# A change to a kernel

A Trainium2 kernel in raw Bass. Each change is traced through the code before it is run; then its result is given, and at the end why.

## The inputs

From the reference program:

~~~python
kernel_name = 'mk_hybrid_d1_jaxref_r8_8e816c'
~~~

The reference program's inputs, by name, type and shape:

~~~text
L0_attn_a_x: float32 [16, 256, 128]
L0_attn_a_Wq: float32 [128, 128]
L0_attn_a_bq: float32 [128]
L0_attn_a_Wk: float32 [128, 128]
L0_attn_a_bk: float32 [128]
L0_attn_a_Wv: float32 [128, 128]
L0_attn_a_bv: float32 [128]
L0_attn_a_Wo: float32 [128, 128]
L0_attn_a_bo: float32 [128]
L0_attn_a_W1: float32 [128, 512]
L0_attn_a_b1: float32 [512]
L0_attn_a_W2: float32 [512, 128]
L0_attn_a_b2: float32 [128]
L0_attn_a_g1: float32 [128]
L0_attn_a_beta1: float32 [128]
L0_attn_a_g2: float32 [128]
L0_attn_a_beta2: float32 [128]
L0_attn_b_Wq: float32 [128, 1024]
L0_attn_b_bq: float32 [1024]
L0_attn_b_Wk: float32 [128, 1024]
L0_attn_b_bk: float32 [1024]
L0_attn_b_Wv: float32 [128, 1024]
L0_attn_b_bv: float32 [1024]
L0_attn_b_Wo: float32 [1024, 128]
L0_attn_b_bo: float32 [128]
L0_ffn_Wqkv: float32 [384, 128]
L0_ffn_bqkv: float32 [384]
L0_ffn_Wo: float32 [128, 128]
L0_ffn_bo: float32 [128]
L0_ffn_g1: float32 [128]
L0_ffn_be1: float32 [128]
L0_ffn_g2: float32 [128]
L0_ffn_be2: float32 [128]
L0_ffn_Wg: float32 [8, 128]
L0_ffn_W1: float32 [8, 128, 512]
L0_ffn_b1: float32 [8, 512]
L0_ffn_W2: float32 [8, 512, 128]
L0_ffn_b2: float32 [8, 128]
~~~

## The kernel

This version passes the check below. Parts that the changes do not touch are left out, as marked.

~~~python
from contextlib import ExitStack
import numpy as np
import concourse.bass as bass
from concourse import mybir
F32 = mybir.dt.float32
I32 = mybir.dt.int32
U32 = mybir.dt.uint32
ALU = mybir.AluOpType
ACT = mybir.ActivationFunctionType
AX = mybir.AxisListType
P = 128
D = 128
S, B = 16, 256
T = S * B
NT = T // P
PAIRS = NT // 2
HA = 16
HM, DM = 4, 32
HB, DB = 16, 64
F = 512
FC = F // P
E = 8
ET = (T + E * (P - 1)) // P
EW = F + F + D
# ... lines 25 to 27 left out
PAY = 2 * D + 1
HAT = 0.125
ROW = 1.0 / (D * HAT)
EPS = 1e-5
NOWHERE = 1 << 20
GUARD_RUN = 4
PAYS = 5
# ... lines 35 to 47 left out
def after(eng, sem, count):
    if not (isinstance(count, int) and count <= 0):
        eng.wait_ge(sem, count)
def build(nc, A, out):
    ctx = ExitStack()
    with ctx:
        def sb(name, shape, dt=F32):
            return ctx.enter_context(nc.sbuf_tensor(name, shape, dt))
        def sem(name):
            return ctx.enter_context(nc.semaphore(name))
        bank = [ctx.enter_context(nc.psum_tensor(f"bank{b}", [P, 512], F32)) for b in range(4)]
        wide = ctx.enter_context(nc.psum_tensor("wide", [P, 2048], F32))
        bank += [wide[:, 512 * b:512 * (b + 1)] for b in range(4)]
        x1_dram = nc.dram_tensor("x1_dram", [T, D], F32)
        x2_dram = nc.dram_tensor("x2_dram", [T, D], F32)
# ... lines 63 to 73 left out
        minus4, eps4 = sb("minus4", [P, 4]), sb("eps4", [P, 4])
        mvs, nmean, var_m = sb("mvs", [P, 3, 4, 2]), sb("nmean", [P, 3, 4]), sb("var_m", [P, 3, 4])
# ... lines 76 to 101 left out
        g2f, b2f = sb("g2f", [P, D]), sb("b2f", [P, D])
# ... lines 103 to 108 left out
        we = sb("we", [P, E, EW])
# ... lines 110 to 113 left out
        xa = sb("xa", [P, NT, D])
# ... lines 115 to 118 left out
        rstd = sb("rstd", [P, 3, 6])
        shift = sb("shift", [P, 3, 4])
# ... lines 121 to 159 left out
        rows_e = sb("rows_e", [P, E * F])
        hid_f = sb("hid_f", [P, 2048])
        def parts(whole, *shapes):
# ... lines 163 to 172 left out
            assert at <= whole.shape[1], at
            return cut
        HALF = 3 * HB * DB
        wa_raw, wa1_raw, wf_raw, wf_t, wfo_raw, row_a2, fold_a = parts(
            early[:, HALF:], (3 * D,), (F,), (3, D), (3 * D,), (D,), (D + F + D,), (P,))
# ... lines 178 to 184 stand in the diff
        hid, = parts(hid_f, (2, FC, 2 * P))
        k_x, p_t = parts(early, (3, HM, 2 * P), (3, 4, 2 * HM, 32))
        _, q_s, p_c, s16, v_m = parts(late, (2 * P,), (3, 2 * P), (3, 2 * P), (3, 2 * HM, 16), (6, 2, P))
        zt_m, zg_t = zt[:, :, :, :].rearrange("p c n t -> p (c n) t"), z0[:, :, :, :].rearrange("p c n t -> p c (n t)")
        we_t, passed, rows_m, rows_c, ends_m = parts(late, (3, EW), (ET, 1 + E), (ET, E), (ET, E), (E, E))
        pay, = parts(rows_e, (PAYS, 2, PAY))
        zs, = parts(rows_e, (ZS, PAY))
        hid_e, = parts(hid_f, (3, FC, P))
# ... lines 193 to 199 left out
        def on(engine):
            def add(f):
                programs[engine].append(f)
                return f
            return add
        @on("gpsimd")
        def _(pool):
# ... lines 207 to 212 left out
            nc.gpsimd.memset(minus4[:, :], -1.0)
            nc.gpsimd.memset(eps4[:, :], EPS)
# ... lines 215 to 220 left out
            def select(out_, in_, pattern, base, mult, op, fill):
                return nc.gpsimd.affine_select(out=out_, in_=in_, compare_op=op, fill=fill, base=base,
                                               pattern=pattern, channel_multiplier=mult)
            select(ident[:, :], zero[:, 0:P], [[-1, P]], 0, 1, ALU.not_equal, 1.0).then_inc(const_step, 1)
            pool.wait_ge(const_step, 6)
            nc.gpsimd.tensor_scalar(centre[:, :], ident[:, :], 1.0, -1.0 / D, ALU.mult, ALU.add).then_inc(eyes_made, 1)
# ... lines 227 to 232 left out
            nc.gpsimd.tensor_scalar(rooms_up[:, :], rooms[:, :], 1.0, (1.0 - P) / 2, ALU.mult, ALU.add).then_inc(const_step, 1)
# ... lines 234 to 251 left out
        w_o_in = sem("w_o_in")
# ... lines 253 to 263 left out
        loads_a = [(row_a2[:, 0:D], row(a["bo"])), (row_a2[:, D:D + F], row(a["b1"])), (row_a2[:, D + F:], row(a["b2"])),
                   (wa_o[:, :], a["Wo"]), (wa1_raw[:, :], a["W1"]),
                   (wa2[:, :, :], a["W2"].rearrange("(c p) d -> p c d", p=P)),
# ... lines 267 to 275 stand in the diff
        loads_o += [(we[:, e, F:2 * F].rearrange("p (c d) -> p c d", c=FC),
                     f["W2"][e].rearrange("(c p) d -> p c d", p=P)) for e in range(E)]
        loads_o += [(bias_b[8 * m:8 * m + 8, :], b[v].rearrange("(c p) -> c p", p=P))
                    for m, v in enumerate(("bq", "bk", "bv"))]
        loads_o += [(bo[:, :], row(b["bo"]).to_broadcast([P, D])),
                    (wb_o[:, :, :], b["Wo"].rearrange("(c p) d -> p c d", p=P))]
        @on("sync")
        def _(sp):
            xs = a["x"].rearrange("s (h p) d -> p (s h) d", p=P)
            for n, (lo, hi) in enumerate(X_PARTS):
                sp.dma_start(xa[:, lo:hi, :], xs[:, lo:hi, :]).then_inc(x_back[n], 16)
# ... lines 287 to 290 left out
            for dst, src in loads_o:
                sp.dma_start(dst, src).then_inc(w_o_in, 16)
# ... lines 293 to 300 left out
        hat_kept = sem("hat_kept")
# ... lines 302 to 309 left out
        def folds(dve):
# ... lines 311 to 314 left out
            nc.vector.tensor_scalar(fold_a[:, :], centre[:, :], col[:, 0:1], col16[:, 1:2], ALU.mult, ALU.add)
            nc.vector.tensor_scalar(fold_f[:, :], centre[:, :], col[:, 2:3], col16[:, 3:4], ALU.mult,
                                    ALU.add).then_inc(folds_made, 1)
            nc.vector.tensor_reduce(out=pmask[:, :], in_=blk16.rearrange("p (q two c) -> p two q c", q=4, two=2)[:, :, :, 0],
                                    axis=AX.X, op=ALU.add).then_inc(fold_step, 1)
            nc.vector.memset(v_r[:, :, :, P:P + 1], 1.0).then_inc(ones_col, 1)
            nc.vector.tensor_reduce(out=b_low[:, :], in_=reached[:, :], axis=AX.X, op=ALU.add).then_inc(fold_step, 1)
# ... lines 322 to 324 left out
            nc.vector.tensor_scalar(token[:, :], token_f[:, :], b_low[:, 0:1], None, ALU.add).then_inc(tokens_made, 1)
        HAT_BANK, HAT_BANK_B = (4, 5), (6, 7)
        def hat(width, lhsT, rhs, bias, dst, **kw):
            return dict(width=width, parts=[(0, width, [(lhsT, rhs)] + ([(spread[:, :], bias)] if bias is not None else []))],
                        dst=dst, **kw)
        hats_a = [hat(3 * D, centre[:, :], wa_raw[:, :], row_a[:, :], wa_qkv[:, :]),
                  hat(D, centre[:, :], ident[:, :], row_a2[:, 0:D], ra0[:, :]),
                  hat(F, fold_a[:, :], wa1_raw[:, :], row_a2[:, D:D + F], wa1[:, :]),
                  hat(D, fold_a[:, :], ident[:, :], row_a2[:, D + F:], ra1[:, :])]
        N_A = len(hats_a)
        turned = [dict(width=3 * D, turns=[(n * D, wf_raw[:, n, :], ident[:, :]) for n in range(3)], dst=wf_t[:, :]),
                  dict(width=D, turns=[(0, wfo_raw[:, :], ident[:, :])], dst=wf_o[:, :]),
                  dict(width=E, turns=[(0, wg_raw[:, :], ident[0:E, 0:E])], dst=wg_t[:, :])]
# ... lines 338 to 345 stand in the diff
                           dst=cols_b[:, :, :].rearrange("p m c -> p (m c)")))
        hats_b = [dict(width=4 * P, dst=wb_t[:, m, c:c + 4, :], cols=cols_b[:, m, c:c + 4],
                        parts=[(n * P, P, [(wb_raw[:, m, (c + n) * P:(c + n + 1) * P], centre[:, :])])
                               for n in range(4)]) for m in range(3) for c in (0, 4)]
        N_T = N_A + len(hats_f) + len(hats_b)
# ... lines 351 to 353 left out
        for h0 in (0, 1, 8, 9):
            lo = DB * (h0 % 2)
            hats_b.append(dict(width=4 * P, dst=vo[:, h0:h0 + 7:2, :], scale=DB ** -0.5,
                               parts=[(n * P, P, [(wb_t[lo:lo + DB, 2, h0 // 2 + n, :], wb_o[lo:lo + DB, h0 // 2 + n, :])])
                                      for n in range(4)]))
# ... lines 359 to 364 stand in the diff
                to = hat_bank(n)
                after(pe, hat_kept, max(n - 1, job.get("after", 0)))
# ... lines 367 to 372 left out
        def with_bias(job):
            return "rows" in job or "cols" in job
        def hat_copies(eng, jobs, first, of_vector=False):
            for n, job in enumerate(jobs, first):
                if with_bias(job) != of_vector:
                    continue
                eng.wait_ge(hat_done, n + 1)
                after(eng, hat_kept, n)
                src = hat_bank(n)[:, 0:job["width"]]
                dst = job["dst"]
                def shaped(x):
                    return x.rearrange("p (n d) -> p n d", n=dst.shape[1]) if len(dst.shape) == 3 else x
                if "rows" in job:
                    copy = nc.vector.scalar_tensor_tensor(out=dst, in0=shaped(job["rows"]), scalar=ROW, in1=shaped(src),
                                                          op0=ALU.mult, op1=ALU.add)
                elif "cols" in job:
                    copy = nc.vector.tensor_tensor(dst, shaped(src), job["cols"].unsqueeze(2).to_broadcast([P, 4, P]),
                                                   ALU.add)
                else:
                    copy = nc.scalar.activation(dst, shaped(src), ACT.Copy, scale=job.get("scale", 1.0))
                copy.then_inc(hat_kept, 1)
# ... lines 394 to 400 left out
        def _(act):
            hat_copies(act, hats_a[:1], 0)
        def later_hats(body_no):
            return slice(body_no, body_no + 1) if isinstance(body_no, int) and 1 <= body_no < N_A else slice(0, 0)
        def tile(x, n):
            return x[:, bass.ds(n, 1), :].rearrange("p a d -> p (a d)")
        def both(x, n):
            return x[:, bass.ds(n * 2, 2), :]
# ... lines 409 to 412 left out
        def roots(pool, slot, body_no, lo, hi, made, step, rstd_made):
# ... lines 414 to 418 left out
            nc.gpsimd.tensor_tensor(spread_m[:, slot, 0, w], st[:, w, 2], st[:, w, 5], ALU.add).then_inc(step, 1)
            pool.wait_ge(step, body_no * 4 + 1)
            nc.gpsimd.tensor_tensor(mean[:, slot, :, w], both_m[:, slot, :, w], minus_half[:, :, w], ALU.mult)
            nc.gpsimd.tensor_scalar(spread_m[:, slot, 1, w], spread_m[:, slot, 0, w], 1.0 / D, EPS, ALU.mult,
                                    ALU.add).then_inc(step, 1)
            pool.wait_ge(step, body_no * 4 + 2)
            nc.gpsimd.tensor_tensor(spread_m[:, slot, 0, w], mean[:, slot, 1, w], mean[:, slot, 1, w],
                                    ALU.mult).then_inc(step, 1)
            pool.wait_ge(step, body_no * 4 + 3)
            nc.gpsimd.tensor_tensor(spread_m[:, slot, 0, w], spread_m[:, slot, 0, w], spread_m[:, slot, 1, w],
                                    ALU.add).then_inc(step, 1)
            pool.wait_ge(step, body_no * 4 + 4)
# ... lines 431 to 435 left out
        a_s = {n: sem("a_" + n) for n in (
# ... lines 437 to 453 left out
        def _(pe):
            g = a_s
            pe.wait_ge(hat_kept, 1)
            def body(i, s, has, lap):
# ... lines 458 to 460 left out
                if isinstance(i, int) and 3 <= i <= 5:
                    pe.wait_ge(hat_kept, min(i - 1, N_A) if i < 4 else N_A)
# ... lines 463 to 519 left out
                if has(5):
# ... lines 521 to 529 left out
                    last.then_inc(g["w2"], 1)
# ... lines 531 to 537 left out
        def _(act):
            g = a_s
            def body(i, s, has, lap):
# ... lines 541 to 547 left out
                if has(1):
                    act.wait_ge(g["kv_rows"], i)
                    rows = KV[:, :].rearrange("p (t n) -> p t n", t=2)
                    nc.scalar.activation(exp_k[:, l, :, :], rows[:, :, 0:P], ACT.Exp, bias=minus1[:, 0:1])
                    nc.scalar.activation(v_r[:, l, :, 0:P], rows[:, :, P:2 * P], ACT.Copy).then_inc(g["v"], 1)
# ... lines 553 to 569 left out
        def _(dve):
            g = a_s
            def body(i, s, has, lap):
                c, l = s % 2, (s - 1) % 2
                if has(6):
                    w2 = w2_bank(i - 6)
                    dve.wait_ge(g["w2"], i - 5)
# ... lines 577 to 586 left out
                if has(2):
                    dve.wait_ge(g["sums"], i - 1)
                    nc.vector.tensor_tensor(kv[:, c, 0, :], QM[:, 256:256 + P], blk8[:, :], ALU.mult)
                    nc.vector.tensor_scalar(kv[:, c, 1, :], blk8[:, :], QM[:, 256 + P:256 + P + 1], None,
                                            ALU.mult).then_inc(g["masked"], 1)
# ... lines 592 to 595 left out
                if has(0) or has(6):
                    dve.wait_ge(g["rstd"], i + 1)
# ... lines 598 to 607 left out
                if has(6):
# ... lines 609 to 611 left out
                    for t in range(2):
                        last = nc.vector.scalar_tensor_tensor(out=xout[:, c, t, :], in0=tmp[:, c, t, :],
                                                              scalar=rstd[:, c, 2 + t:3 + t], in1=xres[:, c, t, :],
                                                              op0=ALU.mult, op1=ALU.add)
                    last.then_inc(g["x1"], 1)
                if has(1):
                    dve.wait_ge(g["v"], i)
                    rows = KV[:, :].rearrange("p (t n) -> p t n", t=2)
                    nc.vector.scalar_tensor_tensor(out=k_r[:, l, :, :], in0=exp_k[:, l, :, :], scalar=1.0,
                                                   in1=rows[:, :, 0:P], op0=ALU.min, op1=ALU.max)
# ... lines 622 to 624 left out
                if has(2):
# ... lines 626 to 628 left out
                    nc.vector.tensor_tensor(att_t[:, c, :], ND[:, 0:256], den[:, c, :], ALU.mult).then_inc(g["att_t"], 1)
# ... lines 630 to 634 left out
                if isinstance(i, int) and i == 0:
                    folds(dve)
            dve.wait_ge(stats_init, 1)
            pipeline(dve, PAIRS, A_DEPTH, 2, body, A_FIRST)
        @on("gpsimd")
        def _(pool):
            g = a_s
            def body(i, s, has, lap):
                c = s % 2
                if has(0) or has(6):
                    made = [(g["stats2"], i - 5)] * has(6) + [(g["stats0"], i + 1)] * has(0)
                    roots(pool, c, i, 0, 4, made, g["step"], g["rstd"])
                if has(3):
                    roots(pool, c, i - 3, 4, 6, [(g["stats1"], i - 2)], g["step1"], g["rstd1"])
                if has(5):
                    if isinstance(i, int) and i == 5:
                        pool.wait_ge(w_a_in, 16 * len(loads_a))
                    after(pool, g["x1"], i - 6)
                    nc.gpsimd.tensor_tensor(xres[:, (s - 5) % 2, :, :], both(xa, i - 5), b2a[:, :].unsqueeze(1).to_broadcast([P, 2, D]),
                                            ALU.add).then_inc(g["xres"], 1)
            pipeline(pool, PAIRS, A_DEPTH, 2, body, A_FIRST)
        @on("sync")
        def _(sp):
            g = a_s
            rows = x1_dram[:, :].rearrange("(h p s) d -> p h s d", p=P, s=S)
            def body(i, s, has, lap):
                if has(6):
                    sp.wait_ge(g["x1"], i - 5)
                    sp.dma_start(rows[:, :, bass.ds(i - 6, 1), :].rearrange("p h a d -> p h (a d)"),
# ... lines 664 to 671 stand in the diff
            pe.wait_ge(a_s["tmp"], PAIRS - 1)
            pe.wait_ge(a_s["z1"], PAIRS)
# ... lines 674 to 686 stand in the diff
        m_s = {k: sem("m_" + k) for k in (
            "stats0", "stats1", "agg0", "agg1", "step", "rstd", "shift", "z0", "z1", "turned0", "turned1", "zt0", "zt1",
            "qv", "kk", "q", "k", "kd", "v", "s", "own", "max", "centred", "exp", "sum", "prob", "p_c", "att", "att_t", "wo",
            "wo_kept", "gate", "gate_read", "best", "seen", "gone0", "hot", "rank", "placed", "pos", "pay_x")}
        p_in = [sem(f"m_p_in{k}") for k in range(3)]
        sorted_ = [sem(f"m_sorted{k}") for k in range(PAYS)]
        wb_in = sem("wb_in")
# ... lines 694 to 699 stand in the diff
        def clear_k(pool, sem_, count):
# ... lines 701 to 707 stand in the diff
            @on("sync")
            def _(sp):
                g = m_s
                for sem_, count in stored_before:
                    sp.wait_ge(sem_, count)
                rows = src_dram[:, :].rearrange("(t p) d -> p t d", p=P)
                for k, (lo, hi) in enumerate(G_PARTS):
                    sp.dma_start(xa[:, lo:hi, :], rows[:, lo:hi, :]).then_inc(x_back[k], 16)
# ... lines 716 to 725 left out
                pipeline(sp, PAIRS, 1, 1, body, PAIRS)
            @on("tensor")
            def _(pe):
                g = m_s
                def body(i, s, has, lap):
# ... lines 731 to 790 left out
                    if has(6):
                        p = i - 6
                        pe.wait_ge(g["z1"], o + p + 1)
                        pe.wait_ge(g["zt0"], o + min(i + 1, PAIRS))
                        after(pe, g["zt1"], o + p)
                        for t in range(2):
                            last = nc.tensor.transpose(TT[:, 256 + t * P:256 + (t + 1) * P], pay[:, p % PAYS, t, 0:D], ident[:, :])
                        last.then_inc(g["turned1"], 1)
                    if has(4):
# ... lines 800 to 803 left out
                        for t in range(2):
                            for h in range(HM):
                                last = nc.tensor.matmul(AV[DM * h:DM * (h + 1), t * P:(t + 1) * P],
# ... lines 807 to 815 stand in the diff
                pipeline(pe, PAIRS, 9, 1, body, PAIRS)
                pe.wait_ge(g["placed"], o + PAIRS)
                nc.tensor.matmul(RB[:, 0:E], ones[:, :], gone[:, LAST, 1, :], start=True, stop=False)
                nc.tensor.matmul(RB[:, 0:E], ones[:, :], hot[:, LAST, 1, :], start=False, stop=True).then_inc(totals, 1)
            @on("scalar")
            def _(act):
                g = m_s
                def body(i, s, has, lap):
# ... lines 824 to 842 left out
                    if has(7):
                        p = i - 7
                        c, c3 = p % PAYS, p % 3
                        act.wait_ge(g["shift"], ob + p + 10)
                        if p >= PAYS:
                            act.wait_ge(sorted_[c], uses(p, PAYS, 32) - 32)
                        for t in range(2):
                            last = nc.scalar.activation(pay[:, c, t, 0:D], tmp[:, c3, t, :], ACT.Identity,
                                                        bias=shift[:, c3, 2 + t:3 + t], scale=rstd[:, c3, 2 + t:3 + t])
# ... lines 852 to 862 left out
                    if has(0):
                        act.wait_ge(g["shift"], ob + i + 1)
                        after(act, g["turned0"], o + i - 2)
                        for t in range(2):
                            last = nc.scalar.activation(z1[:, i % 3, t, :], tile(xa, i * 2 + t), ACT.Identity,
                                                        bias=shift[:, i % 3, t:t + 1], scale=rstd[:, i % 3, t:t + 1])
# ... lines 869 to 874 left out
                    if has(1):
# ... lines 876 to 881 left out
                            rows_h = slice(DM * h, DM * (h + 1))
                            last = nc.scalar.activation(k_x[rows_h, c, h, :], KB[rows_h, 0:256], ACT.Copy)
# ... lines 884 to 889 stand in the diff
                def body(i, s, has, lap):
                    scores = SB[:, 0:2 * HM * 32].rearrange("p (g two k) -> p g two k", two=2, k=16)
                    logits = GB[:, 0:2 * E].rearrange("p (t e) -> p t e", t=2)
                    weight = rank_w[:, :].unsqueeze(1).to_broadcast([P, 2, E])
                    if has(13):
                        p = i - 13
                        dve.wait_ge(g["best"], 2 * (o + p) + 2)
                        nc.vector.tensor_tensor(hot[:, p % 3, :, :], weight, best[:, :].unsqueeze(2).to_broadcast([P, 2, E]),
                                                ALU.is_equal).then_inc(g["gone0"], 1)
                    if has(8):
                        c = (i - 8) % 3
                        dve.wait_ge(g["sum"], 3 * (o + i - 8) + 2)
                        nc.vector.tensor_tensor(inv2[:, c, :, :], inv[:, c, :].unsqueeze(2).to_broadcast([P, 2 * HM, 2]),
                                                pmask[:, :].unsqueeze(1).to_broadcast([P, 2 * HM, 2]),
                                                ALU.mult).then_inc(g["sum"], 1)
                    if has(13):
                        p, c = i - 13, (i - 13) % 3
                        dve.wait_ge(g["gone0"], o + p + 1)
                        nc.vector.tensor_tensor(gone[:, c, 1, :], gone[:, c, 0, :], hot[:, c, 0, :],
                                                ALU.add).then_inc(g["hot"], 1)
# ... lines 910 to 917 left out
                    if has(8):
                        p, c = i - 8, (i - 8) % 3
                        dve.wait_ge(g["sum"], 3 * (o + p) + 3)
                        nc.vector.tensor_tensor(p_x[:, c, :, :, :],
                                                s16[:, c, :, :].unsqueeze(2).to_broadcast([P, 2 * HM, 2, 16]),
                                                inv2[:, c, :, :].unsqueeze(3).to_broadcast([P, 2 * HM, 2, 16]),
                                                ALU.mult).then_inc(g["prob"], 1)
                    if has(7):
                        p, c = i - 7, (i - 7) % 3
                        dve.wait_ge(g["own"], 2 * (o + p) + 1)
                        nc.vector.scalar_tensor_tensor(out=s16[:, c, :, :], in0=scores[:, :, 1, :], scalar=pmask[:, 1:2],
                                                       in1=s16[:, c, :, :], op0=ALU.mult, op1=ALU.add).then_inc(g["own"], 1)
# ... lines 930 to 939 stand in the diff
                        nc.vector.tensor_reduce(out=mx[:, c, :], in_=s16[:, c, :, :], axis=AX.X, op=ALU.max).then_inc(g["max"], 1)
                        dve.wait_ge(g["max"], o + p + 1)
                        nc.vector.tensor_tensor(s16[:, c, :, :], s16[:, c, :, :], mx[:, c, :].unsqueeze(2).to_broadcast([P, 2 * HM, 16]),
# ... lines 943 to 948 left out
                    if has(6):
# ... lines 950 to 954 left out
                        nc.vector.tensor_tensor(k_x[2 * DM:, c, 2:4, :], KB[2 * DM:, 0:256].unsqueeze(1).to_broadcast([2 * DM, 2, 256]),
                                                k_mask[2 * DM:, :].unsqueeze(2).to_broadcast([2 * DM, 2, 256]),
                                                ALU.mult).then_inc(g["kd"], 1)
                    if has(13):
                        p = i - 13
                        dve.wait_ge(g["rank"], o + p + 1)
                        nc.vector.tensor_tensor(place[:, :, :], RB[:, 0:2 * E].rearrange("p (t e) -> p t e", t=2),
                                                hot[:, p % 3, :, :], ALU.mult).then_inc(g["placed"], 1)
                    if has(12):
                        p = i - 12
                        after(dve, g["hot"], o + p)
                        nc.vector.tensor_tensor(gone[:, p % 3, 0, :], gone[:, (p - 1) % 3, 1, :], hot[:, (p - 1) % 3, 1, :], ALU.add)
                    if has(13):
                        p = i - 13
                        dve.wait_ge(g["placed"], o + p + 1)
                        if p >= 3:
                            dve.wait_ge(sorted_[(p - 3) % PAYS], uses(p - 3, PAYS, 32))
# ... lines 972 to 976 left out
                    if has(7):
                        p, c = i - 7, (i - 7) % 3
                        dve.wait_ge(g["exp"], o + p + 1)
                        nc.vector.tensor_reduce(out=sums[:, c, :], in_=s16[:, c, :, :], axis=AX.X, op=ALU.add).then_inc(g["sum"], 1)
                    if has(12):
                        p = i - 12
                        dve.wait_ge(g["best"], 2 * (o + p) + 1)
                        nc.vector.tensor_tensor(seen[:, :, :], logits, best[:, :].unsqueeze(2).to_broadcast([P, 2, E]),
                                                ALU.is_ge).then_inc(g["gate_read"], 1)
                        dve.wait_ge(g["gate_read"], o + p + 1)
                        nc.vector.tensor_tensor(seen[:, :, :], seen[:, :, :], weight, ALU.mult).then_inc(g["seen"], 1)
# ... lines 988 to 994 stand in the diff
                    if has(12):
                        p = i - 12
                        dve.wait_ge(g["seen"], o + p + 1)
                        nc.vector.tensor_reduce(out=best[:, :], in_=seen[:, :, :], axis=AX.X, op=ALU.max).then_inc(g["best"], 1)
                    if has(11):
# ... lines 1000 to 1005 stand in the diff
                        nc.vector.reciprocal(inv[:, c, :], sums[:, c, :]).then_inc(g["sum"], 1)
                    if has(0):
                        for k, (lo, _) in enumerate(G_PARTS):
                            if 2 * i == lo:
                                dve.wait_ge(x_back[k], 16 * (2 * n + 2))
# ... lines 1011 to 1016 stand in the diff
                if n > 0:
                    dve.wait_ge(totals, n)
# ... lines 1019 to 1023 left out
                pipeline(dve, PAIRS, 14, 1, body, PAIRS)
            @on("gpsimd")
            def _(pool):
                g = m_s
                def body(i, s, has, lap):
# ... lines 1029 to 1048 stand in the diff
                        nc.gpsimd.tensor_tensor(pay[:, p % PAYS, :, D:2 * D], both(xa, p),
                                                b2f[:, :].unsqueeze(1).to_broadcast([P, 2, D]), ALU.add).then_inc(g["pay_x"], 1)
                    if has(11):
                        p = i - 11
                        for made in ("z1", "pay_x", "pos"):
                            pool.wait_ge(g[made], o + p + 1)
                        for t in range(2):
                            nc.gpsimd.indirect_dma_start(
                                sorted_dram[n][:, :], bass.IndirectOffsetOnAxis(ap=pos[:, p % 3, t:t + 1], axis=0),
                                pay[:, p % PAYS, t, :], None).then_inc(sorted_[p % PAYS], 16)
                pipeline(pool, PAIRS, 12, 1, body, PAIRS)
        r_step, tabled = (sem("r_" + k) for k in ("step", "tabled"))
        R_STEPS = 19
        ROUND = 3.0 * 2 ** 29
        assert P == 128
        REPEAT = 16
        assert ET - NT < REPEAT <= NT
        def table(n):
            @on("vector")
            def _(dve):
# ... lines 1069 to 1073 left out
                def over_j(x):
                    return x.unsqueeze(1).to_broadcast([P, ET, E])
                dve.wait_ge(totals, n + 1)
                link(nc.vector.tensor_copy(room_end[:, :], bank[7][:, 0:E]))
# ... lines 1078 to 1082 left out
                link(nc.vector.tensor_tensor(ends_m[:, :, :], upto[:, :, :], n_tiles[:, :].unsqueeze(1).to_broadcast([P, E, E]),
                                             ALU.mult))
                link(nc.vector.tensor_reduce(out=ends[:, :], in_=ends_m[:, :, :], axis=AX.X, op=ALU.add))
                nc.vector.tensor_tensor(tile_off[:, :], rooms[:, :], n_tiles[:, :], ALU.add)
                link(nc.vector.tensor_scalar(beyond[:, :], tile_no[:, :], ends[:, E - 1:E], float(-REPEAT * P), ALU.is_ge,
                                             ALU.mult))
                link(nc.vector.tensor_tensor(tile_off[:, :], tile_off[:, :], ends[:, :], ALU.subtract))
                link(nc.vector.tensor_tensor(tile_of[:, :], tile_no[:, :], beyond[:, :], ALU.add))
                over_e = tile_of[:, :].unsqueeze(2).to_broadcast([P, ET, E])
                link(nc.vector.tensor_tensor(rows_m[:, :, :], over_e, over_j(tile_off[:, :]), ALU.add))
                link(nc.vector.tensor_tensor(passed[:, :, 1:], over_e, over_j(ends[:, :]), ALU.is_ge))
                link(nc.vector.tensor_tensor(rows_c[:, :, :], rows_m[:, :, :], over_j(room_last[:, :]), ALU.min))
                link(nc.vector.tensor_tensor(rows_c[:, :, :], rows_c[:, :, :], passed[:, :, 0:E], ALU.mult))
# ... lines 1096 to 1112 left out
        def experts(n, target):
# ... lines 1114 to 1118 left out
            def _(pool):
                g = e_s
                def body(i, s, has, lap):
# ... lines 1122 to 1124 left out
                    if has(3):
                        pool.wait_ge(g["var"], o + i - 2)
                        nc.gpsimd.tensor_tensor(rstd[:, s % 3, 0:1], var_e[:, s % 3, :], half_neg[:, 0:1],
                                                ALU.pow).then_inc(g["rstd"], 1)
# ... lines 1129 to 1135 left out
            def _(sp):
                g = e_s
                sp.wait_ge(tabled, n * 2 + 1)
                for k in range(PAYS):
                    sp.wait_ge(sorted_[k], 32 * (n + 1) * len(range(k, PAIRS, PAYS)))
# ... lines 1141 to 1148 left out
            def _(pe):
                g = e_s
                def body(i, s, has, lap):
# ... lines 1152 to 1170 left out
                    if has(2):
                        pe.wait_ge(g["relu_a"], o + i - 1)
                        pe.wait_ge(g["relu_b"], o + i - 1)
                        pe.wait_ge(g["w2"], o + i - 1)
                        after(pe, g["tmp"], o + i - 4)
                        for m in range(FC):
                            nc.tensor.matmul(VB[c2][:, 0:P], hid_e[:, c2, m, :], we_t[:, c2, F + m * P:F + (m + 1) * P],
                                             start=(m == 0), stop=False)
                        nc.tensor.matmul(VB[c2][:, 0:P], zt[:, c2, 0, 0:P], we_t[:, c2, 2 * F:], start=False,
# ... lines 1180 to 1182 left out
            def _(act):
                g = e_s
                def body(i, s, has, lap):
# ... lines 1186 to 1193 left out
                    if has(0):
                        after(act, g["hid_b"], o + i - 2)
                        e = act.value_load(owner[0:1, bass.ds(i, 1)], min_val=0, max_val=E - 1)
# ... lines 1197 to 1202 stand in the diff
                g = e_s
                def body(i, s, has, lap):
                    c, c1 = s % 3, (s - 1) % 3
# ... lines 1206 to 1217 left out
                    if has(4):
                        dve.wait_ge(g["rstd"], o + i - 3)
                        nc.vector.scalar_tensor_tensor(out=tmp[:, c1, 0, :], in0=VB[c1][:, 0:P], scalar=mv[:, c1, 0:1],
                                                       in1=g2f[:, :], op0=ALU.subtract, op1=ALU.mult).then_inc(g["tmp"], 1)
                    if has(3):
                        dve.wait_ge(g["agg"], o + i - 2)
                        nc.vector.tensor_scalar_add(var_e[:, c, :], mv[:, c, 1:2], EPS).then_inc(g["var"], 1)
                    if has(4):
# ... lines 1226 to 1229 left out
                        nc.vector.tensor_tensor(dest[:, c1, :], row[:, 2 * D:].bitcast(U32), drop[:, bass.ds(i, 1)], ALU.add).then_inc(g["dest"], 1)
                        nc.vector.scalar_tensor_tensor(out=xout[:, c1, 0, :], in0=tmp[:, c1, 0, :],
                                                       scalar=rstd[:, c1, 0:1], in1=row[:, D:2 * D], op0=ALU.mult,
                                                       op1=ALU.add).then_inc(g["y"], 1)
                    if has(0):
                        after(dve, g["v"], o + i - 2)
                        nc.vector.tensor_copy(we_t[:, c, F:], we[:, bass.ds(e, 1), F:].rearrange("p a n -> p (a n)"))\
                            .then_inc(g["w2"], 1)
                dve.wait_ge(tabled, n * 2 + 2)
                pipeline(dve, ET, 5, ZS, body, FIRST)
        def block_b():
            b_s = {k: sem("b_" + k) for k in (
                "stats0", "step", "rstd", "z0", "z", "turned", "zt", "gram", "gram_kept", "xw", "xw_kept", "fac", "fac_kept",
# ... lines 1243 to 1245 left out
            def stored_to(k, count):
                return count + (16 * (PAIRS // 2) if k < 2 else 0)
            DEPTH, FIRST = 4, 7
            TB, MB, OB = bank[0], bank[1], bank[2]
# ... lines 1250 to 1252 left out
            def _(sp):
                for k in range(3):
                    sp.wait_ge(stored[k], times(k, 3, 1))
                rows = x2_dram[:, :].rearrange("(t p) d -> p t d", p=P)
                for k, (lo, hi) in enumerate(G_PARTS):
                    sp.dma_start(xa[:, lo:hi, :], rows[:, lo:hi, :]).then_inc(x_back[k], 16)
# ... lines 1259 to 1266 left out
            def _(pool):
                g = b_s
                def body(i, s, has, lap):
                    roots(pool, s % 3, i, 0, 2, [(g["stats0"], i + 1)], g["step"], g["rstd"])
                    pool.wait_ge(g["z0"], i + 1)
                    nc.gpsimd.tensor_tensor(z1[:, s % 3, :, :], z0[:, s % 3, :, :], hats[:, :, :], ALU.add).then_inc(g["z"], 1)
# ... lines 1273 to 1275 left out
            def _(pe):
                g = b_s
                def body(i, s, has, lap):
# ... lines 1279 to 1305 left out
                    if has(2):
                        pe.wait_ge(g["xw_kept"], i - 1)
                        after(pe, g["fac_kept"], i - 2)
                        for h in range(HB):
                            lo = DB * (h % 2)
# ... lines 1311 to 1336 left out
            def _(dve):
                g = b_s
                def body(i, s, has, lap):
# ... lines 1340 to 1346 left out
                    if has(3):
                        dve.wait_ge(g["m"], i - 2)
                        nc.vector.tensor_tensor(m_sb[:, c, :], MB[:, 0:P], bo[:, :], ALU.add).then_inc(g["m_kept"], 1)
                    if has(0):
                        dve.wait_ge(g["rstd"], i + 1)
# ... lines 1352 to 1357 left out
                    if has(3):
                        dve.wait_ge(g["out"], i - 2)
                        after(dve, b_stored[c], stored_to(c, lap(3) * 16))
                        nc.vector.tensor_tensor(xout[:, c, :, :], OB[:, 0:256].rearrange("p (t d) -> p t d", t=2),
                                                both(xa, i - 3), ALU.add).then_inc(g["x3"], 1)
                dve.wait_ge(w_o_in, 16 * len(loads_o))
# ... lines 1364 to 1371 left out
        def _(sp):
            sp.wait_ge(m_s["s"], PAIRS)
# ... lines 1374 to 1428 left out
~~~

## The check

Each version is built for the chip and then run in the instruction-level simulator with its race detector on. The run must end, and the outputs must be finite and agree with the reference within bounds. A version can fail by a data race, a semaphore race, a deadlock, NaN or inf, wrong values, a read of memory that it has not written, or a refusal by the build. The simulator fills memory that was never written with NaN and refuses most reads of bytes that still belong to an earlier tile. The race detector takes semaphore waits and drains, with what follows from them, as order. Queue order serves between TensorE's matmuls and transposes, except in the row-tile case below; on another engine it does not order a compute instruction's write after an earlier compute instruction's read, whatever the distance. It also counts as data races, when nothing orders them, two engines on one PSUM bank and 32-partition quadrant, reads included; two matmuls from different row tiles of one tiling mode into one bank and quadrant; and two Pool instructions in which different Q7 cores both read or both write the same 16 partitions, the cores being counted from each operand's start partition. A wait on an engine's compute instruction covers its earlier compute instructions. Most reads of SBUF or PSUM bytes last written under another tensor's name are refused, padding included.

## Change 1, to the kernel above

~~~diff
--- before.py
+++ after.py
@@ -178,7 +178,7 @@
         bias_b, fold_f = parts(late, (P,), (P,))
         wb_raw, wb_t = parts(early, (3, HB * DB), (3, HB // 2, D))
         bias_b2, row_f, row_a = parts(rows_f, (E * D,), (4 * D,), (3 * D,))
-        bias_b1 = rows_e
+        bias_b1 = [rows_e[:, 0:E // 2 * F], hid_f[:, 0:E // 2 * F]]
         row_f, row_a, row_a2 = row_f[0:1], row_a[0:1], row_a2[0:1]
         k_r, exp_q, exp_k, kv, den, xres = parts(
             early[:, 0:HALF], (2, 2, P), (2, 2 * P), (2, 2, P), (2, 2, P), (2, 2 * P), (2, 2, D))
@@ -267,9 +267,11 @@
                    (col[:, 0:1], column(a["g1"])), (col[:, 1:2], column(a["beta1"])),
                    (col[:, 2:3], column(f["g1"])), (col[:, 3:4], column(f["be1"])),
                    (g2a[:, :], row(a["g2"]).to_broadcast([P, D])), (b2a[:, :], row(a["beta2"]).to_broadcast([P, D]))]
+        def bias_rows(half):
+            return f["b1"].rearrange("(h e) n -> h (e n)", h=2)[half:half + 1].to_broadcast([P, E // 2 * F])
         loads_o = [(wf_raw[:, :, :], f["Wqkv"].rearrange("(c p) d -> p c d", p=P)), (wfo_raw[:, :], f["Wo"]),
                    (wg_raw[:, :], f["Wg"]), (row_f[:, 0:3 * D], row(f["bqkv"])), (row_f[:, 3 * D:], row(f["bo"])),
-                   (bias_b1[:, :], f["b1"].rearrange("(a e) n -> a (e n)", a=1).to_broadcast([P, E * F])),
+                   (bias_b1[0], bias_rows(0)),
                    (bias_b2[:, :], f["b2"].rearrange("(a e) n -> a (e n)", a=1).to_broadcast([P, E * D])),
                    (g2f[:, :], row(f["g2"]).to_broadcast([P, D])), (b2f[:, :], row(f["be2"]).to_broadcast([P, D]))]
         loads_o += [(we[:, e, 0:F], f["W1"][e]) for e in range(E)]
@@ -338,8 +340,8 @@
         hats_f = turned + [hat(3 * D, centre[:, :], wf_t[:, :], row_f[:, 0:3 * D], wf_qkv[:, :], after=N_A + 1),
                            hat(D, centre[:, :], ident[:, :], row_f[:, 3 * D:], rf0[:, :]),
                            hat(E, fold_f[:, :], wg_t[:, :], None, wg[:, :], after=N_A + 3)]
-        hats_f += [hat(F, fold_f[:, :], we[:, e, 0:F], None, we[:, e, 0:F], rows=bias_b1[:, e * F:(e + 1) * F])
-                   for e in range(E)]
+        hats_f += [hat(F, fold_f[:, :], we[:, e, 0:F], None, we[:, e, 0:F],
+                       rows=bias_b1[e // 4][:, e % 4 * F:(e % 4 + 1) * F]) for e in range(E)]
         hats_f += [hat(4 * D, fold_f[:, :], ident4, None, we[:, e:e + 4, 2 * F:], rows=bias_b2[:, e * D:(e + 4) * D])
                    for e in (0, 4)]
         hats_f.append(dict(width=3 * HB // 2, turns=[(0, bias_b[0:24, :], ident[0:24, 0:24])], scale=ROW,
@@ -359,6 +361,8 @@
         N_F = N_A + len(hats_f)
         N_HATS = N_F + len(hats_b)
         def hat_bank(n):
+            if N_A + 10 <= n < N_F:
+                return bank[1 + n % 2]
             return bank[(HAT_BANK if n < N_A else HAT_BANK_B)[n % 2]]
         def hat_products(pe, jobs, first):
             for n, job in enumerate(jobs, first):
@@ -664,8 +668,9 @@
                                  xout[:, s % 2, :, :]).then_inc(a_stored[s % 2], 16)
             pipeline(sp, PAIRS, A_DEPTH, 2, body, A_FIRST)
         HATS_FIRST = 10
-        HATS_SOON = {1: (10, 12), 2: (12, 14), 3: (14, 16), 4: (16, 17)}
-        assert len(hats_f) == HATS_SOON[4][1]
+        HATS_LATE = {PAIRS + 1: (10, 11), PAIRS + 2: (11, 12), PAIRS + 3: (12, 13), PAIRS + 4: (13, 14), PAIRS + 5: (14, 16),
+                     PAIRS + 6: (16, 17)}
+        assert len(hats_f) == HATS_LATE[PAIRS + 6][1]
         @on("tensor")
         def _(pe):
             pe.wait_ge(w_o_in, 16 * len(loads_o))
@@ -674,13 +679,15 @@
             hat_products(pe, hats_f[:HATS_FIRST], N_A)
         @on("scalar")
         def _(act):
+            act.wait_ge(a_s["w2"], PAIRS)
+            act.dma_start(bias_b1[1], bias_rows(1)).then_inc(w_o_in, 16)
             hat_copies(act, hats_f[:HATS_FIRST], N_A)
         @on("vector")
         def _(dve):
             dve.wait_ge(w_o_in, 16 * len(loads_o))
             hat_copies(dve, hats_f[:HATS_FIRST], N_A, of_vector=True)
         def hats_between(n, i):
-            lo, hi = HATS_SOON[i] if n == 0 and isinstance(i, int) and i in HATS_SOON else (0, 0)
+            lo, hi = HATS_LATE[i] if n == 0 and i in HATS_LATE else (0, 0)
             return hats_f[lo:hi], N_A + lo
         G_PARTS = ((0, 2), (2, 12), (12, 22), (22, 32))
         assert len(G_PARTS) == len(X_PARTS)
@@ -694,6 +701,7 @@
         totals, cleared = sem("m_totals"), sem("m_cleared")
         LAST = (PAIRS - 1) % 3
         M_BODIES = PAIRS + 9
+        PAY_X_BY_DVE, MEANS_BY_DVE = PAIRS - 4, PAIRS - 5
         def clear_p(dve, hats):
             dve.wait_ge(hat_kept, hats)
             nc.vector.memset(p_t[:, :, :, :], 0.0).then_inc(p_cleared, 1)
@@ -701,7 +709,7 @@
             pool.wait_ge(sem_, count)
             nc.gpsimd.memset(k_x[:, :, :, :], 0.0).then_inc(k_cleared, 1)
         def attention_block(n, src_dram, stored_before):
-            o, ob = n * PAIRS, n * M_BODIES
+            o, ob, os_, oa = n * PAIRS, n * M_BODIES, n * (MEANS_BY_DVE + 9), n * (2 * PAIRS - MEANS_BY_DVE)
             TT, QV, KB, SB, WO, AV, GB, RB = (bank[k] for k in range(8))
             def uses(pair, slots, each):
                 return each * (n * len(range(pair % slots, PAIRS, slots)) + pair // slots + 1)
@@ -807,9 +815,9 @@
                                                         v_m[:, p % 6, t, DM * h:DM * (h + 1)], p_t[:, c, :, t * HM + h, :],
                                                         start=True, stop=True)
                         last.then_inc(g["att"], 1)
+                    if n == 0 and i == PAIRS + 1:
+                        pe.wait_ge(g["v"], o + PAIRS)
                     hat_products(pe, *hats_between(n, i))
-                    if n == 0 and i == 5:
-                        pe.wait_ge(hat_kept, N_F)
                 if n == 0:
                     pe.wait_ge(hat_kept, N_A + HATS_FIRST)
                     pe.wait_ge(a_s["tmp"], PAIRS)
@@ -884,6 +892,7 @@
                         last.then_inc(g["k"], 1)
                     hat_copies(act, *hats_between(n, i - 1))
                 pipeline(act, PAIRS, 8, 1, body, PAIRS)
+                hat_copies(act, *hats_between(n, PAIRS + 6))
             @on("vector")
             def _(dve):
                 g = m_s
@@ -930,10 +939,19 @@
                     if has(11):
                         p, c = i - 11, (i - 11) % 3
                         dve.wait_ge(g["stats1"], o + p + 1)
-                        after(dve, g["step"], ob + p + 7)
+                        after(dve, g["step"], os_ + min(p + 7, MEANS_BY_DVE + 9))
+                        if p >= MEANS_BY_DVE:
+                            after(dve, g["rstd"], ob + p + 7)
+                            after(dve, g["shift"], ob + p + 7)
                         for k in (2, 3):
                             last = nc.vector.bn_aggr(mvs[:, c, k, :], stats[:, c, k, :])
-                        last.then_inc(g["agg1"], 1)
+                        if p < MEANS_BY_DVE:
+                            last.then_inc(g["agg1"], 1)
+                        else:
+                            last.then_inc(g["agg0"], 1)
+                            dve.wait_ge(g["agg0"], oa + PAIRS + p - MEANS_BY_DVE + 1)
+                            nc.vector.tensor_scalar_add(var_m[:, c, 2:], mvs[:, c, 2:, 1], EPS)
+                            nc.vector.tensor_scalar_mul(nmean[:, c, 2:], mvs[:, c, 2:, 0], -1.0).then_inc(g["agg1"], 1)
                     if has(7):
                         p, c = i - 7, (i - 7) % 3
                         dve.wait_ge(g["own"], 2 * (o + p) + 2)
@@ -988,7 +1006,7 @@
                     if has(1):
                         p, c = i - 1, (i - 1) % 3
                         dve.wait_ge(g["stats0"], o + p + 1)
-                        after(dve, g["step"], ob + p - 2)
+                        after(dve, g["step"], os_ + p - 2)
                         for k in (0, 1):
                             last = nc.vector.bn_aggr(mvs[:, c, k, :], stats[:, c, k, :])
                         last.then_inc(g["agg0"], 1)
@@ -1000,6 +1018,9 @@
                         p = i - 11
                         nc.vector.tensor_copy(pay[:, p % PAYS, :, 2 * D:].rearrange("p t a -> p (t a)").bitcast(U32),
                                               token[:, p * 2:(p + 1) * 2])
+                        if p >= PAY_X_BY_DVE:
+                            nc.vector.tensor_tensor(pay[:, p % PAYS, :, D:2 * D], both(xa, p),
+                                                    b2f[:, :].unsqueeze(1).to_broadcast([P, 2, D]), ALU.add).then_inc(g["pay_x"], 1)
                     if has(7):
                         p, c = i - 7, (i - 7) % 3
                         dve.wait_ge(g["sum"], 3 * (o + p) + 1)
@@ -1011,6 +1032,8 @@
                             elif 2 * i < lo < 2 * i + 2:
                                 dve.wait_ge(x_back[k], 16 * (2 * n + 2))
                         bn([tile(xa, i * 2), tile(xa, i * 2 + 1)], i % 3, 0, g["stats0"])
+                    if n == 0 and i == PAIRS + 7:
+                        dve.wait_ge(w_o_in, 16 * (len(loads_o) + 1))
                     hat_copies(dve, *hats_between(n, i - 6), of_vector=True)
                     if n == 0 and i == 1:
                         clear_p(dve, N_A + HATS_FIRST)
@@ -1029,20 +1052,21 @@
                     if has(0) or has(9):
                         w, c = slice(0 if has(0) else 2, 4 if has(9) else 2), i % 3
                         if has(0):
-                            pool.wait_ge(g["agg0"], o + i + 1)
+                            pool.wait_ge(g["agg0"], oa + i + 1)
                             after(pool, g["z0"], o + i - 2)
                         if has(9):
                             pool.wait_ge(g["agg1"], o + i - 8)
                             after(pool, g["z1"], o + i - 11)
-                        nc.gpsimd.tensor_tensor(var_m[:, c, w], mvs[:, c, w, 1], eps4[:, w], ALU.add)
-                        nc.gpsimd.tensor_tensor(nmean[:, c, w], mvs[:, c, w, 0], minus4[:, w], ALU.mult).then_inc(g["step"], 1)
-                        pool.wait_ge(g["step"], ob + i + 1)
+                        if i - 9 < MEANS_BY_DVE:
+                            nc.gpsimd.tensor_tensor(var_m[:, c, w], mvs[:, c, w, 1], eps4[:, w], ALU.add)
+                            nc.gpsimd.tensor_tensor(nmean[:, c, w], mvs[:, c, w, 0], minus4[:, w], ALU.mult).then_inc(g["step"], 1)
+                            pool.wait_ge(g["step"], os_ + i + 1)
                         nc.gpsimd.tensor_tensor(rstd[:, c, w], var_m[:, c, w], half_neg[:, w], ALU.pow).then_inc(g["rstd"], 1)
                         pool.wait_ge(g["rstd"], ob + i + 1)
                         nc.gpsimd.tensor_tensor(shift[:, c, w], nmean[:, c, w], rstd[:, c, w], ALU.mult).then_inc(g["shift"], 1)
                     if n == 0 and i == 0:
                         clear_k(pool, a_s["x1"], PAIRS)
-                    if has(8):
+                    if has(8) and i - 8 < PAY_X_BY_DVE:
                         p = i - 8
                         if p >= PAYS:
                             pool.wait_ge(sorted_[p % PAYS], uses(p, PAYS, 32) - 32)
@@ -1197,6 +1221,8 @@
                         nc.scalar.activation(we_t[:, c, 0:F], we[:, bass.ds(e, 1), 0:F].rearrange("p a n -> p (a n)"),
                                              ACT.Copy).then_inc(g["w1"], 1)
                 act.wait_ge(tabled, n * 2 + 2)
+                if n == 0:
+                    act.wait_ge(hat_kept, N_F)
                 pipeline(act, ET, 2, 3, body, 6)
             @on("vector")
             def _(dve):
~~~

### Trace

1. Hunks in order.
   - `bias_b1` becomes two halves: `rows_e[:, 0:2048]` and `hid_f[:, 0:2048]`.
   - `loads_o` keeps one entry for `b1`, now half 0 only.
   - `hats_f` rows index `bias_b1[e // 4]`.
   - `hat_bank` sends jobs N_A+10..N_F-1 to banks 1 and 2.
   - `HATS_SOON` becomes `HATS_LATE`, bodies 17..22 (PAIRS = 16).
   - Scalar waits `a_s["w2"]` and starts a DMA of half 1 that increments `w_o_in`.
   - `PAY_X_BY_DVE` = 12 and `MEANS_BY_DVE` = 11 move late work from Pool to Vector, with new bases `os_` and `oa`.
   - Tensor gets a wait on `v` and loses the `hat_kept` wait at i == 5.
   - Scalar gets a tail `hat_copies`. Vector gets a wait on 16*(len(loads_o)+1). Scalar in `experts` waits `hat_kept` N_F.

2. Shapes. E // 2 * F = 2048, the width of `hid_f`. Job indices in `hats_f`: 0-2 turns, 3-5 hats, 6-13 for e = 0..7, 14-15 for `b2`, 16 for `cols_b`. The first ten jobs use e = 0..3, all from half 0. Jobs 10-13 use e = 4..7, half 1. The indexing `e % 4 * F` stays inside 2048. This closes.

3. Who owned `hid_f` before? `hid, = parts(hid_f, (2, FC, 2 * P))` fills all 2048 columns in the first block. Its last reader there is the w2 matmul. Scalar's `act.wait_ge(a_s["w2"], PAIRS)` follows all of them, and they follow the writers they consume. The next user is `hid_e` in `experts`, where Scalar now waits `hat_kept` N_F. The bytes are safely reused.

4. Do the late bodies exist on each engine? The Tensor pipeline of depth 9 reaches i = 23, so 17..22 run. Scalar with depth 8 reaches i = 22 and calls with i-1, up to 21. The appended call covers 22, which is job 16, a Scalar copy. Vector with depth 14 reaches 28 and calls with i-6, up to 22. Every job is copied once.

5. Can the hats wait in a circle? Job 12 (n = 16) at Tensor body 19 needs `hat_kept` 15, so job 10 copied in Vector body 23. Tensor body 19 also needs z1 of pair 13, hence Pool body 22 and Vector body 24, which is after body 23 anyway. Job 10's products in Tensor body 17 need z1 of pair 11, hence Vector body 22. Each dependency points backwards, so no cycle shows.

6. Banks. n = 14 uses bank 1 (QV), n = 15 uses bank 2 (KB). The new `pe.wait_ge(g["v"], o + PAIRS)` covers the v reader. The last KB readers produce k and kd, which the score products consume; those Tensor waits are in left-out lines. Alternating banks also rely on `after(pe, hat_kept, n - 1)`, which frees the bank two jobs back.

7. Semaphore counts of the moved means. `step` rises only while i-9 < 11, bodies 0..19, giving 20 = MEANS_BY_DVE + 9, matching `os_`. `agg0` gets 16 + 5 = 21 = 2*16 - 11, matching `oa`. At p = 11 the Vector wait is 16 + 0 + 1 = 17, correct after all 16 first-stage increments. For p = 15 the count is 21.

8. Do Vector's writes of `var_m` and `nmean` overtake Pool's reads? The slot's last reader is Pool body p+6, whose `rstd` and `shift` increments reach ob+p+7. Vector waits for both values. `mvs` for p = 11..13 waits on `step` 18, 19, 20. Closed by the lines `after(dve, g["rstd"], ob + p + 7)` and its `shift` partner.

9. `pay_x` now has two incrementing engines. Can Vector's increment for p = 12 (body 23) precede Pool's for p = 11 (body 19)? In body 23, Vector's stage 12 for pair 11 reads logits first. These descend from z1 of pair 11, which waits `shift` ob+21, made by Pool body 20. That is after Pool's body 19. The slot's scatter of pair 7 is also waited in stage 13 of that body (`sorted_[(p - 3) % PAYS]` with p = 10). Ordered.

10. `w_o_in` now has increments from two queues. Sync: `sp.dma_start(dst, src).then_inc(w_o_in, 16)` for each of L = len(loads_o) loads. Scalar: `act.dma_start(bias_b1[1], bias_rows(1)).then_inc(w_o_in, 16)`. Waits in the next phase: Tensor and Vector each `wait_ge(w_o_in, 16 * len(loads_o))`, i.e. 16L. Total available is 16(L+1).

11. Can Scalar's increment count toward the 16L wait? Scalar's DMA needs only `a_s["w2"]` at 16. The last w2 matmul belongs to the first block, before Tensor's `pe.wait_ge(w_o_in, ...)` in program order, so it does not follow that wait. The printed first block waits `w_a_in` and `hat_kept` but never `w_o_in`; none of the `loads_o` destinations printed is an operand of that block. Nothing printed puts Scalar's DMA after the Sync loads.

12. By hand: with L-1 Sync loads counted (16L-16), Scalar's DMA adds 16 and the wait at 16L can be met without the increment of one Sync load, say `wb_o` or `bias_b`. The Trainium skill, on DMA semaphores, states that two DMAs in flight sharing one semaphore let a wait pass before the earlier has landed, and that completion is not ordered across queues. Before the change the same wait was the full total, so no subset could meet it.

13. Does a later line rescue it? Vector's `dve.wait_ge(w_o_in, 16 * (len(loads_o) + 1))` at body 23 is a full count, but comes long after the two 16L waits have let `hat_products` and `hat_copies` run. Scalar's own queue does not wait on `w_o_in`. The ambiguity stands: the increment is unordered with the waits on every schedule.

14. Weighing. The moved statistics close on printed lines; the bank moves and buffer reuse close too, in part on left-out lines. The fault left is `w_o_in`: waits at 16L that different sets of increments can meet. The forecast is a semaphore race, unless a left-out line in the first block waits for `w_o_in` before the last w2.

Verdict before the run: it fails with a semaphore race (chance of passing: 17 in 100).

### Result

The version failed with a semaphore race.

~~~text
SemaphoreRace: Activation (I-2968) increments semaphore 106:w_o_in from 480 to 496 and is not ordered after PE (I-9219)'s wait for it >= 480, which can be met by SP (I-65) (incremented it to 48), SP (I-66) (incremented it to 64), SP (I-67) (incremented it to 80), SP (I-68) (incremented it to 96), SP (I-69) (incremented it to 112), SP (I-70) (incremented it to 128), SP (I-71) (incremented it to 144), SP (I-72) (incremented it to 160), SP (I-73) (incremented it to 176), SP (I-74) (incremented it to 192), SP (I-75) (incremented it to 208), SP (I-76) (incremented it to 224), SP (I-77) (incremented it to 240), SP (I-78) (incremented it to 256), SP (I-79) (incremented it to 272), SP (I-80) (incremented it to 288), SP (I-81) (incremented it to 304), SP (I-82) (incremented it to 320), SP (I-83) (incremented it to 336), SP (I-84) (incremented it to 352), SP (I-85) (incremented it to 368), SP (I-8
~~~

## Trying a fix

Steps 10 to 12 found it: the `act.dma_start` of `bias_b1[1]` is I-2968, raising `w_o_in` to 496, while Tensor's 480 is 16 times the 30 Sync loads. Vector's equal wait has the same slip. The message is cut. Ordering Scalar's increment after those 30 mends both.

~~~diff
--- before.py
+++ after.py
@@ -681,4 +681,5 @@
         def _(act):
             act.wait_ge(a_s["w2"], PAIRS)
+            act.wait_ge(w_o_in, 16 * len(loads_o))
             act.dma_start(bias_b1[1], bias_rows(1)).then_inc(w_o_in, 16)
             hat_copies(act, hats_f[:HATS_FIRST], N_A)
~~~

Scalar now starts its load only after all 30 Sync increments, so the step to 496 cannot help meet a wait for 480, while Vector's wait for 496 still counts everything. Sync's printed loads need nothing from this point of Scalar, and Tensor already waits for 480 before the products Scalar copies, so no deadlock is expected. The remaining risk is a hidden fault in the late bank use or moved statistics, whose neighbours are partly left out. Chance of passing: 83 in 100.

The patched version passed the check.

The pass confirms that waiting for all 30 Sync loads before Scalar's load starts removes the race; the patched version was not run on a chip. It cures the fault and keeps the whole change. It gives up any overlap of `bias_b1[1]`'s load with the Sync loads.

## Why change 1 failed

For a wait for at least a count, an increment that it did not count is safe when ordered after the wait, or after the increments that the wait counted; Scalar's had neither order. The Trainium skill's DMA page describes the hazard, measured on trn2; whether a load is still in flight here on a chip is not settled.

The trace in hindsight. The forecast was right. Steps 10 to 12 decided it: waits at 16L, a total of 16(L+1), and nothing ordering Scalar's DMA after all 30 Sync increments.

Step 14 kept open a left-out first-block wait on `w_o_in`; the message closes that, since it finds no such order. Step 3 leaned on a left-out reader of `hid_f`, and step 6 on left-out Tensor waits for bank 2. The patched version, which differs by one added wait, supports their conclusions and those on counts and cycles, in the simulator only. The trace named no second fault, and none showed.

To carry over. When an increment is added to a semaphore that already has waits at an earlier total, check that it is ordered after each such wait, or after the increments which that wait counts; a wait on work that follows neither does not order it.
